# A change to a kernel

A Trainium2 kernel in raw Bass. Each change is traced through the code before it is run; then its result is given, and at the end why.

## The inputs

From the reference program:

~~~python
kernel_name = 'mk_dlrm_tower_d1_rec_r8_702ea5'
~~~

The reference program's inputs, by name, type and shape:

~~~text
r_dense_x: float32 [2048, 128]
ids: int32 [2048, 26]
tbl_0: float32 [1250, 128]
tbl_1: float32 [12500, 128]
tbl_2: float32 [1250, 128]
tbl_3: float32 [125000, 128]
tbl_4: float32 [1250, 128]
tbl_5: float32 [1250, 128]
tbl_6: float32 [1000, 128]
tbl_7: float32 [1000, 128]
tbl_8: float32 [12500, 128]
tbl_9: float32 [1000, 128]
tbl_10: float32 [1000, 128]
tbl_11: float32 [1000, 128]
tbl_12: float32 [1000, 128]
tbl_13: float32 [1250, 128]
tbl_14: float32 [12500, 128]
tbl_15: float32 [1000, 128]
tbl_16: float32 [1000, 128]
tbl_17: float32 [12500, 128]
tbl_18: float32 [12500, 128]
tbl_19: float32 [1000, 128]
tbl_20: float32 [12500, 128]
tbl_21: float32 [1250, 128]
tbl_22: float32 [1000, 128]
tbl_23: float32 [1250, 128]
tbl_24: float32 [1250, 128]
tbl_25: float32 [12500, 128]
W_top1: float32 [479, 512]
b_top1: float32 [512]
W_top2: float32 [512, 256]
b_top2: float32 [256]
W_top3: float32 [256, 1]
~~~

## The kernel

This version passes the check below.

~~~python
from contextlib import ExitStack
import concourse.bass as bass
from concourse import mybir
F32 = mybir.dt.float32
F32R = mybir.dt.float32r
I32 = mybir.dt.int32
I16 = mybir.dt.int16
ALU = mybir.AluOpType
ACT = mybir.ActivationFunctionType
B, D, F = 2048, 128, 26
NF = F + 1
H1, H2 = 512, 256
P = 128
TILE = P
STEP = 2 * TILE
TILES, STEPS = B // TILE, B // STEP
N1, N2 = H1 // P, H2 // P
OH_FIELDS = (6, 7, 9, 10, 11, 12, 15, 16, 19, 22)
OH_ROWS = 1000
NOH = len(OH_FIELDS)
KT = 8
OH_P = OH_ROWS // KT
UNIT = 2
UNITS = NOH // UNIT
FILLS = KT
BUFS = 12
ACT_STEPS, ACT_FILLS = 3, 2
DVE_FILLS = FILLS - ACT_FILLS
RUNS, RUN, PITCH = 3, 171, 172
FILL = RUNS * RUN
assert UNIT * STEP <= FILL and RUN < PITCH
GATHERED = tuple(f for f in range(F) if f not in OH_FIELDS)
NG = len(GATHERED)
NV = NG + 1
SLOT_OF = (F,) + GATHERED + OH_FIELDS
QF = 4
NQ = NG // QF
assert NOH % UNIT == 0 and OH_P * KT == OH_ROWS and OH_P <= P and NG % QF == 0
PIECES = ((0, OH_P // 16 * 16), (OH_P // 16 * 16, OH_P))
RING = 8
FIRST_ORDER = ((0, 0), (1, 0), (0, 1), (0, 2), (1, 1), (0, 3), (0, 4), (1, 2), (1, 3), (1, 4))
FIRST_PLACES = (2, 3, 4, 5, 0, 1, 2, 3, 4, 5)
AHEAD = 4
S4, SM, HALF_P = 4, 2, 64
GROUPS = TILE // S4
BANKG = 8
GBANKS = GROUPS // BANKG
GCOLS = SM * NF
DQ, DB = 4, 3
LAST_D = DQ * DB + 1
LAST_N = NF // DB
KZ = DQ * NF + LAST_N
ROW_J = NF + LAST_D
Z_DMAS = DQ + DB
WRAP = NF - LAST_D
TURN_DMAS = 2 * S4
HALVES = 2
HG, HT = GROUPS // HALVES, TILE // HALVES
assert NF * (NF - 1) // 2 == NF * LAST_D and LAST_N * DB == NF and KZ <= P
def quads_of(tile):
    quads = [(1 + QF * k, QF) for k in range(NQ)]
    if tile == TILES - 1:
        quads[-1:] = [(NG - QF + 1, QF - 1), (NG, 1)]
    return quads
def quad_at(tile, k):
    return sum(len(quads_of(b)) for b in range(tile)) + k
def quad_slot(tile, k):
    return quads_of(tile)[k][0]
def quad_width(tile, k):
    return quads_of(tile)[k][1]
def act_makes(t, h):
    return t < ACT_STEPS and h >= DVE_FILLS
def tower_kernel(nc, x, ids_g, ids_oh, gathered, oh_tables, w1_pairs, w1_dense, w2, w3, b1, b2, out):
    ctx = ExitStack()
    with ctx:
        sb = lambda name, shape, dt=F32: ctx.enter_context(nc.sbuf_tensor(name, shape, dt))
        ps = lambda name, shape: ctx.enter_context(nc.psum_tensor(name, shape, F32))
        sem = lambda name: ctx.enter_context(nc.semaphore(name))
        ident = sb("ident", [P, P])
        row_i = sb("row_i", [P, KT], I32)
        row_of = sb("row_of", [P, KT])
        row_act = sb("row_act", [P, KT])
        tab = sb("tab", [P, NOH, 2, KT, D], F32R)
        NSTAGE = 6
        with nc.sbuf_tensor("stage", [P, NSTAGE, KT * D], F32) as stage:
            pass
        w1_sb = sb("w1_sb", [P, DB + 1, H1])
        w2_sb = sb("w2_sb", [P, N1, H2])
        z = [sb(f"z{e}", [P, 2, S4, DB, GROUPS]) for e in range(2)]
        h1 = sb("h1", [P, N1, STEP])
        h2 = sb("h2", [P, N2, STEP])
        w3_sb = sb("w3_sb", [P, N2])
        b1_sb = sb("b1_sb", [P, N1])
        b2_sb = sb("b2_sb", [P, N2])
        idx = sb("idx", [P, quad_at(TILES, 0), QF], I32)
        xs = [sb(f"xs{e}", [P, STEP]) for e in range(2)]
        rows = [sb(f"rows{r}", [P, QF, D]) for r in range(RING)]
        ids_b = sb("ids_b", [P, UNITS + 1, RUNS, PITCH], I16)
        onehot = [sb(f"onehot{r}", [P, FILL + 1], F32R) for r in range(BUFS)]
        emb = [sb(f"emb{e}", [P, STEP, NF]) for e in range(2)]
        gram = sb("gram", [P, SM, NF, GROUPS])
        y_sb = sb("y_sb", [HALF_P + 1, TILE])
        turn = [nc.dram_tensor(f"turn{u}", (S4 * NF, ROW_J * GROUPS), F32) for u in range(2)]
        ps_t = [ps(f"ps_t{i}", [P, QF, TILE]) for i in range(2)]
        ps_g = [ps(f"ps_g{i}", [P, 512]) for i in range(2)]
        ps_o = [ps(f"ps_o{i}", [P, UNIT, STEP]) for i in range(2)]
        ps_l = [ps(f"ps_l{i}", [P, 2, STEP]) for i in range(2)]
        consts_made = sem("consts_made")
        row_made = sem("row_made")
        row_act_made = sem("row_act_made")
        small_in = sem("small_in")
        idx_in = [sem(f"idx_in{i}") for i in range(2)]
        ids_in = [sem(f"ids_in{i}") for i in range(UNITS + 1)]
        x_in = [sem(f"x_in{u}") for u in range(2)]
        x_kept = sem("x_kept")
        rows_in = [sem(f"rows_in{r}") for r in range(RING)]
        chunk_in = [sem(f"chunk_in{r}") for r in range(NSTAGE)]
        chunk_h = sem("chunk_h")
        chunk_l = sem("chunk_l")
        gram_zeroed = sem("gram_zeroed")
        onehot_made = sem("onehot_made")
        distance_made = sem("distance_made")
        onehot_act = sem("onehot_act")
        onehot_used = sem("onehot_used")
        unit_kept = sem("unit_kept")
        quad_turned = sem("quad_turned")
        quad_kept = sem("quad_kept")
        gram_done = sem("gram_done")
        gram_kept = [sem(f"gram_kept{h}") for h in range(2)]
        turn_out = [sem(f"turn_out{u}") for u in range(2)]
        z_in = [sem(f"z_in{u}") for u in range(2)]
        half_out = [sem(f"half_out{a}") for a in range(HALVES)]
        half_in = [sem(f"half_in{a}") for a in range(HALVES)]
        weights_in = sem("weights_in")
        w1_done = sem("w1_done")
        w1_tail = sem("w1_tail")
        h1_made = sem("h1_made")
        w2_done = sem("w2_done")
        h2_made = sem("h2_made")
        w3_done = sem("w3_done")
        y_made = sem("y_made")
        y_out = sem("y_out")
        block = ctx.enter_context(nc.Block())
        f32 = lambda ap: ap.bitcast(F32)
        def chunk_count(n):
            return 16 * len(PIECES) * (n // NSTAGE + 1)
        def parts_of(n):
            return stage[0:OH_P, n % NSTAGE, :], [tab[0:OH_P, n, part].rearrange("p k d -> p (k d)") for part in range(2)]
        def rows_loaded(tile, k):
            m = quad_at(tile, k)
            return 16 * sum(quad_width(b, c) for b in range(tile + 1) for c in range(len(quads_of(b)))
                            if quad_at(b, c) <= m and quad_at(b, c) % RING == m % RING)
        def unit_at(t, o):
            return FIRST_ORDER.index((t, o)) if t < 2 else len(FIRST_ORDER) + UNITS * (t - 2) + o
        def units_to(t):
            return 1 + max(unit_at(t, o) for s, o in FIRST_ORDER if s == t) if t < 2 else unit_at(t + 1, 0)
        def fill_at(t, o, h):
            return unit_at(t, o) * FILLS + h
        def made_by_act(t, o, h):
            return ACT_FILLS * unit_at(t, o) + h - DVE_FILLS + 1
        def made_by_dve(t, o, h):
            shared = min(unit_at(t, o), unit_at(ACT_STEPS, 0))
            return DVE_FILLS * shared + FILLS * (unit_at(t, o) - shared) + h + 1
        def last_made(t):
            return (DVE_FILLS if t < ACT_STEPS else FILLS) - 1
        def ids_at(t, o):
            return FIRST_PLACES[unit_at(t, o)] if t < 2 else o
        def ids_before(t, o):
            places = [(s, b) for s, b in FIRST_ORDER if ids_at(s, b) == ids_at(t, o) and unit_at(s, b) < unit_at(t, o)]
            return (t - 1, o) if t > 2 else places[-1] if places else None
        def ids_loaded(t, o):
            before = ids_before(t, o)
            return 16 + (ids_loaded(*before) if before else 0)
        def by_vector(e, a, b, c0, c1):
            return emb[e][:, c0:c1, a:b]
        def x_of(t):
            return emb[t % 2][:].rearrange("p (u g s) f -> p u s g f", u=2, s=S4)[:, :, :, :, 0]
        def strip_at(s):
            return HALF_P * (s // SM) + NF * (s % SM), s % SM
        def strip_out(u, s):
            p, c = strip_at(s)
            to = turn[u].ap().rearrange("(s i) n -> s i n", s=S4)
            own = gram[p:p + NF, c].rearrange("p j g -> p (j g)")
            wrap = gram[p + WRAP:p + NF, c].rearrange("p j g -> p (j g)")
            return [(own, to[s, :, 0:NF * GROUPS]), (wrap[:, 0:LAST_D * GROUPS], to[s, WRAP:, NF * GROUPS:])]
        def z_back(tile):
            row = ROW_J * GROUPS
            u, e = tile % 2, tile // 2 % 2
            to = z[e][:, u].rearrange("p s d g -> p s (d g)")
            return [(bass.AP(turn[u], (DB * q + 1) * GROUPS, [[row + GROUPS, NF], [NF * row, S4], [1, DB * GROUPS]]),
                     to[NF * q:NF * (q + 1), :, :]) for q in range(DQ)] + [
                    (bass.AP(turn[u], LAST_D * GROUPS + LAST_N * blk * (row + GROUPS),
                             [[row + GROUPS, LAST_N], [NF * row, S4], [1, GROUPS]]),
                     z[e][DQ * NF:KZ, u, :, blk, :]) for blk in range(DB)]
        def half_out_to(a, s):
            p, c = strip_at(s)
            size = NF * HG
            row = ROW_J * HG
            at = (a * S4 + s) * NF * row
            flat = gram[0:P].rearrange("p s j g -> p (s j g)")[:, (SM * a + c) * size:(SM * a + c + 1) * size]
            return [(flat[p:p + NF, :], bass.AP(turn[1], at, [[row, NF], [1, size]])),
                    (flat[p + WRAP:p + NF, 0:LAST_D * HG], bass.AP(turn[1], at + WRAP * row + size, [[row, LAST_D], [1, LAST_D * HG]]))]
        def z_half(a):
            size = S4 * DB * HG
            return z[(STEPS - 1) % 2][:, 1].rearrange("p s d g -> p (s d g)")[:, size * a:size * (a + 1)]
        def half_back(a):
            row = ROW_J * HG
            at = a * S4 * NF * row
            to = z_half(a).rearrange("p (s n) -> p s n", s=S4)
            blocks = z_half(a).rearrange("p (s d g) -> p s d g", s=S4, d=DB)
            return [(bass.AP(turn[1], at + (DB * q + 1) * HG, [[row + HG, NF], [NF * row, S4], [1, DB * HG]]),
                     to[NF * q:NF * (q + 1), :, :]) for q in range(DQ)] + [
                    (bass.AP(turn[1], at + LAST_D * HG + LAST_N * blk * (row + HG), [[row + HG, LAST_N], [NF * row, S4], [1, HG]]),
                     blocks[DQ * NF:KZ, :, blk, :]) for blk in range(DB)]
        def tail_cols(part):
            return slice(0, TILE) if part == 0 else slice(TILE + HT * (part - 1), TILE + HT * part)
        def tail_chunk(part, n):
            if part == 0:
                return ps_o[0][:].rearrange("p a b -> p (a b)")[:, TILE * n:TILE * (n + 1)]
            if part == 1:
                return (ps_o[1], ps_t[0])[n // 2][:, n % 2, 0:HT]
            return ps_g[n // 2][:, HT * (n % 2):HT * (n % 2 + 1)]
        def tail_h2(part, n):
            return ps_t[1][:, n, 0:HT] if part == 2 else ps_l[0][:, n, tail_cols(part)]
        def tail_y(part):
            return HALF_P * (part > 0), slice(0, TILE) if part == 0 else slice(HT * (part - 1), HT * part)
        def gram_of(tile, h):
            if tile < TILES - 1:
                return gram[0:P].rearrange("p s j g -> p (s j) g")[:, :, BANKG * h:BANKG * (h + 1)]
            a, k = h * BANKG // HG, h % (HG // BANKG)
            return gram[0:P].rearrange("p s j g -> p (s j g)").rearrange("p (a n g) -> p a n g", a=HALVES, g=HG)[
                :, a, :, BANKG * k:BANKG * (k + 1)]
        def products_of(h):
            return ps_g[h % 2][0:P, 0:BANKG * GCOLS].rearrange("p (g c) -> p c g", c=GCOLS)
        @block.gpsimd
        def _(pool):
            nc.gpsimd.memset(ident[:], 0.0).then_inc(consts_made, 1)
            nc.gpsimd.iota(row_i[:], pattern=[[1, KT]], base=0, channel_multiplier=KT).then_inc(consts_made, 1)
            pool.wait_ge(consts_made, 2)
            nc.gpsimd.affine_select(out=ident[:], in_=ident[:], compare_op=ALU.not_equal, fill=1.0, base=0,
                                    pattern=[[-1, P]], channel_multiplier=1).then_inc(consts_made, 1)
            def gather(tile, k):
                m = quad_at(tile, k)
                if m >= RING:
                    pool.wait_ge(quad_turned, m - RING + 1)
                for i in range(quad_width(tile, k)):
                    f = SLOT_OF[quad_slot(tile, k) + i]
                    nc.gpsimd.indirect_dma_start(
                        out=rows[m % RING][:, i, :], out_offset=None,
                        in_=gathered[GATHERED.index(f)],
                        in_offset=bass.IndirectOffsetOnAxis(ap=idx[:, m, i:i + 1], axis=0),
                    ).then_inc(rows_in[m % RING], 16)
            for tile in range(TILES):
                if tile < 2:
                    pool.wait_ge(idx_in[tile], 16)
                for k in range(len(quads_of(tile))):
                    gather(tile, k)
        @block.sync
        def _(sp):
            def load_x(t):
                if t >= 2:
                    sp.wait_ge(w1_done, 2 * (t - 1))
                sp.dma_start(xs[t % 2][:], x[t]).then_inc(x_in[t % 2], 16)
            def load_ids(t, o):
                before = ids_before(t, o)
                if before:
                    sp.wait_ge(onehot_made, made_by_dve(*before, last_made(before[0])))
                    if act_makes(before[0], FILLS - 1):
                        sp.wait_ge(onehot_act, made_by_act(*before, FILLS - 1))
                i = ids_at(t, o)
                sp.dma_start(ids_b[:, i], ids_oh[t, o].partition_broadcast(P)).then_inc(ids_in[i], 16)
            def load_chunk(n):
                if n >= AHEAD:
                    sp.wait_ge(chunk_l, n - AHEAD + 1)
                rows_of = oh_tables[n].rearrange("(p k) d -> p (k d)", k=KT)
                for a, b in PIECES:
                    sp.dma_start(stage[a:b, n % NSTAGE, :], rows_of[a:b, :]).then_inc(chunk_in[n % NSTAGE], 16)
            def load_weights():
                sp.dma_start(w1_sb[0:KZ, 0:DB, :], w1_pairs).then_inc(weights_in, 16)
                sp.dma_start(w1_sb[:, DB, :], w1_dense).then_inc(weights_in, 16)
                sp.dma_start(w2_sb[:], w2).then_inc(weights_in, 16)
            def spread(tile):
                u = tile % 2
                for h in range(2):
                    sp.wait_ge(gram_kept[h], GBANKS // 2 * (tile + 1))
                if tile >= 2:
                    sp.wait_ge(z_in[u], Z_DMAS * 16 * (tile // 2))
                for s in range(S4):
                    for src, to in strip_out(u, s):
                        sp.dma_start(to, src).then_inc(turn_out[u], 16)
            def fetch_z(tile):
                u = tile % 2
                t = tile // 2
                if t >= 2:
                    sp.wait_ge(w1_done, 2 * (t - 1))
                sp.wait_ge(turn_out[u], TURN_DMAS * 16 * (tile // 2 + 1))
                for src, to in z_back(tile):
                    sp.dma_start(to, src).then_inc(z_in[u], 16)
            def store_y(t):
                sp.wait_ge(y_made, t + 1)
                for u in range(2):
                    sp.dma_start(out.rearrange("b o -> o b")[:, STEP * t + TILE * u:STEP * t + TILE * (u + 1)],
                                 y_sb[HALF_P * u:HALF_P * u + 1, :]).then_inc(y_out, 16)
            def spread_half(a):
                for h in range(2):
                    sp.wait_ge(gram_kept[h], GBANKS // 2 * (TILES - 1) + a + 1)
                sp.wait_ge(z_in[1], Z_DMAS * 16 * (STEPS - 1))
                for s in range(S4 // 2):
                    for src, to in half_out_to(a, s):
                        sp.dma_start(to, src).then_inc(half_out[a], 16)
            def fetch_half(a):
                sp.wait_ge(w1_done, 2 * (STEPS - 2))
                sp.wait_ge(half_out[a], TURN_DMAS * 16)
                for src, to in half_back(a)[:DQ]:
                    sp.dma_start(to, src).then_inc(half_in[a], 16)
            def store_tail(part):
                sp.wait_ge(y_made, STEPS + part)
                p, cols = tail_y(part)
                to = tail_cols(part)
                a = STEP * (STEPS - 1)
                sp.dma_start(out.rearrange("b o -> o b")[:, a + to.start:a + to.stop], y_sb[p:p + 1, cols]).then_inc(y_out, 16)
            sp.dma_start(idx[:, 0:NQ, :], ids_g[:, 0:NQ, :]).then_inc(idx_in[0], 16)
            for n in range(AHEAD):
                load_chunk(n)
            load_ids(*FIRST_ORDER[4])
            load_ids(*FIRST_ORDER[5])
            load_chunk(4)
            sp.dma_start(idx[:, NQ:, :], ids_g[:, NQ:, :]).then_inc(idx_in[1], 16)
            load_x(0)
            load_chunk(5)
            load_chunk(6)
            load_ids(*FIRST_ORDER[6])
            load_chunk(7)
            load_ids(*FIRST_ORDER[7])
            load_chunk(8)
            load_ids(*FIRST_ORDER[8])
            load_chunk(9)
            load_ids(*FIRST_ORDER[9])
            for dst, src in ((b1_sb, b1), (b2_sb, b2), (w3_sb, w3)):
                sp.dma_start(dst[:], src).then_inc(small_in, 16)
            load_x(1)
            load_ids(2, 0)
            spread(0)
            load_ids(2, 1)
            load_ids(2, 2)
            sp.wait_ge(chunk_l, NOH)
            fetch_z(0)
            load_weights()
            load_ids(2, 3)
            load_ids(2, 4)
            for t in range(1, STEPS):
                spread(2 * t - 1)
                fetch_z(2 * t - 1)
                if t == STEPS - 1:
                    store_y(t - 2)
                if t + 2 < STEPS:
                    load_ids(t + 2, 0)
                    load_ids(t + 2, 1)
                    load_ids(t + 2, 2)
                spread(2 * t)
                fetch_z(2 * t)
                if t + 1 < STEPS:
                    load_x(t + 1)
                if t + 2 < STEPS:
                    load_ids(t + 2, 3)
                    load_ids(t + 2, 4)
                if t + 2 < STEPS:
                    store_y(t - 1)
            spread_half(0)
            spread_half(1)
            fetch_half(0)
            store_y(STEPS - 2)
            fetch_half(1)
            for part in range(1 + HALVES):
                store_tail(part)
            sp.wait_ge(y_out, 32 * (STEPS - 1) + 16 * (1 + HALVES))
        @block.scalar
        def _(act):
            def chunk(n):
                act.wait_ge(chunk_in[n % NSTAGE], chunk_count(n))
                at, (hi, _) = parts_of(n)
                nc.scalar.copy(hi, at).then_inc(chunk_h, 1)
            def make(t, o):
                act.wait_ge(ids_in[ids_at(t, o)], ids_loaded(t, o))
                for h in range(DVE_FILLS, FILLS):
                    n = fill_at(t, o, h)
                    if n >= BUFS:
                        act.wait_ge(onehot_used, n - BUFS + 1)
                    nc.scalar.activation(onehot[n % BUFS][0:OH_P, 0:FILL].rearrange("p (a b) -> p a b", a=RUNS),
                                         ids_b[0:OH_P, ids_at(t, o), :, 0:RUN], ACT.Abs, bias=row_act[0:OH_P, h:h + 1], scale=-1.0
                                         ).then_inc(distance_made, 1)
                for h in range(DVE_FILLS, FILLS):
                    to = onehot[fill_at(t, o, h) % BUFS][0:OH_P, 0:FILL]
                    act.wait_ge(distance_made, made_by_act(t, o, h))
                    nc.scalar.activation(to, f32(to), ACT.Relu, bias=1.0, scale=-1.0).then_inc(onehot_act, 1)
            def keep_unit(t, o):
                n = unit_at(t, o)
                act.wait_ge(onehot_used, fill_at(t, o, FILLS - 1) + 1)
                a = NV + UNIT * o
                nc.scalar.copy(by_vector(t % 2, a, a + UNIT, 0, STEP), ps_o[n % 2][:].rearrange("p f b -> p b f")).then_inc(unit_kept, 1)
            def keep_quad(tile, k):
                m = quad_at(tile, k)
                a, b = quad_slot(tile, k), quad_slot(tile, k) + quad_width(tile, k)
                cols = TILE * (tile % 2)
                act.wait_ge(quad_turned, m + 1)
                nc.scalar.copy(by_vector(tile // 2 % 2, a, b, cols, cols + TILE), ps_t[m % 2][:, 0:b - a, :].rearrange("p f b -> p b f")
                               ).then_inc(quad_kept, 1)
            def keep_bank(tile, h):
                if tile and h == 1:
                    act.wait_ge(turn_out[(tile - 1) % 2], TURN_DMAS * 16 * ((tile + 1) // 2))
                act.wait_ge(gram_done, GBANKS * tile + h + 1)
                nc.scalar.copy(gram_of(tile, h), products_of(h)).then_inc(gram_kept[h % 2], 1)
            def keep_gram(tile):
                for h in range(1, GBANKS, 2):
                    keep_bank(tile, h)
            def spread_half(a):
                for h in range(2):
                    act.wait_ge(gram_kept[h], GBANKS // 2 * (TILES - 1) + a + 1)
                act.wait_ge(z_in[1], Z_DMAS * 16 * (STEPS - 1))
                for s in range(S4 // 2, S4):
                    for src, to in half_out_to(a, s):
                        act.dma_start(to, src).then_inc(half_out[a], 16)
            def fetch_half(a):
                act.wait_ge(half_out[a], TURN_DMAS * 16)
                for src, to in half_back(a)[DQ:]:
                    act.dma_start(to, src).then_inc(half_in[a], 16)
            def layer1(t, bank):
                act.wait_ge(w1_done, 2 * t + bank + 1)
                for i in range(2):
                    n = 2 * bank + i
                    nc.scalar.activation(h1[:, n, :], ps_l[bank][:, i, :], ACT.Relu, bias=b1_sb[:, n:n + 1]
                                         ).then_inc(h1_made, 1)
            def layer2(t):
                act.wait_ge(w2_done, t + 1)
                if t:
                    act.wait_ge(w3_done, t)
                for n in range(N2):
                    last = nc.scalar.activation(h2[:, n, :], ps_l[0][:, n, :], ACT.Relu, bias=b2_sb[:, n:n + 1])
                last.then_inc(h2_made, 1)
            def tail_layer1(part):
                for half in range(2):
                    act.wait_ge(w1_tail, 2 * part + (half if part else 1) + 1)
                    for n in range(2 * half, 2 * half + 2):
                        nc.scalar.activation(h1[:, n, tail_cols(part)], tail_chunk(part, n), ACT.Relu,
                                             bias=b1_sb[:, n:n + 1]).then_inc(h1_made, 1)
            def tail_layer2(part):
                act.wait_ge(w2_done, STEPS + part)
                act.wait_ge(w3_done, STEPS - 1)
                for n in range(N2):
                    last = nc.scalar.activation(h2[:, n, tail_cols(part)], tail_h2(part, n), ACT.Relu, bias=b2_sb[:, n:n + 1])
                last.then_inc(h2_made, 1)
            def keep_x(t):
                act.wait_ge(x_in[t % 2], 16 * (t // 2 + 1))
                nc.scalar.copy(x_of(t), xs[t % 2][:].rearrange("p (u s g) -> p u s g", s=S4, g=GROUPS)).then_inc(x_kept, 1)
            for t, o in FIRST_ORDER[:4]:
                act.dma_start(ids_b[:, ids_at(t, o)], ids_oh[t, o].partition_broadcast(P)).then_inc(ids_in[ids_at(t, o)], 16)
            act.wait_ge(consts_made, 2)
            nc.scalar.activation(row_act[:], row_i[:], ACT.Abs).then_inc(row_act_made, 1)
            act.wait_ge(row_act_made, 1)
            make(0, 0)
            chunk(0)
            chunk(1)
            chunk(2)
            make(1, 0)
            chunk(3)
            keep_unit(0, 0)
            keep_quad(0, 0)
            chunk(4)
            make(0, 1)
            keep_unit(1, 0)
            keep_quad(0, 1)
            chunk(5)
            make(0, 2)
            keep_x(0)
            keep_unit(0, 1)
            keep_quad(0, 2)
            chunk(6)
            make(1, 1)
            keep_unit(0, 2)
            keep_quad(0, 3)
            chunk(7)
            make(0, 3)
            keep_unit(1, 1)
            keep_quad(1, 0)
            chunk(8)
            make(0, 4)
            keep_unit(0, 3)
            keep_quad(1, 1)
            chunk(9)
            make(1, 2)
            keep_unit(0, 4)
            keep_quad(1, 2)
            make(1, 3)
            keep_unit(1, 2)
            keep_gram(0)
            keep_quad(1, 3)
            make(1, 4)
            keep_unit(1, 3)
            keep_gram(1)
            make(2, 0)
            keep_unit(1, 4)
            act.wait_ge(small_in, 48)
            for t in range(1, STEPS - 1):
                a, b = 2 * t, 2 * t + 1
                shared = t + 1 < ACT_STEPS
                keep_x(t)
                keep_quad(a, 0)
                if shared:
                    make(t + 1, 1)
                keep_unit(t + 1, 0)
                keep_quad(a, 1)
                if shared:
                    make(t + 1, 2)
                keep_unit(t + 1, 1)
                keep_quad(a, 2)
                if shared:
                    make(t + 1, 3)
                keep_unit(t + 1, 2)
                keep_quad(a, 3)
                layer1(t - 1, 0)
                layer1(t - 1, 1)
                keep_gram(a)
                keep_quad(b, 0)
                if shared:
                    make(t + 1, 4)
                keep_unit(t + 1, 3)
                keep_quad(b, 1)
                keep_quad(b, 2)
                layer2(t - 1)
                keep_quad(b, 3)
                if t < STEPS - 2:
                    keep_unit(t + 1, 4)
                    keep_gram(b)
                else:
                    keep_gram(b)
                    keep_unit(t + 1, 4)
            t, a, b = STEPS - 1, TILES - 2, TILES - 1
            keep_x(t)
            for k in range(NQ):
                keep_quad(a, k)
            keep_gram(a)
            layer1(t - 1, 0)
            layer1(t - 1, 1)
            keep_quad(b, 0)
            keep_quad(b, 1)
            layer2(t - 1)
            keep_quad(b, 2)
            keep_quad(b, 3)
            keep_quad(b, 4)
            keep_bank(b, 1)
            spread_half(0)
            keep_bank(b, 3)
            spread_half(1)
            fetch_half(0)
            tail_layer1(0)
            fetch_half(1)
            tail_layer2(0)
            tail_layer1(1)
            tail_layer1(2)
            tail_layer2(1)
            tail_layer2(2)
        @block.vector
        def _(dve):
            def chunk(n):
                dve.wait_ge(chunk_h, n + 1)
                at, (hi, lo) = parts_of(n)
                nc.vector.tensor_tensor(lo, at, f32(hi), ALU.subtract).then_inc(chunk_l, 1)
            def make(t, o, h):
                n = fill_at(t, o, h)
                if act_makes(t, h):
                    return
                if h == 0:
                    dve.wait_ge(ids_in[ids_at(t, o)], ids_loaded(t, o))
                if n >= BUFS:
                    dve.wait_ge(onehot_used, n - BUFS + 1)
                nc.vector.tensor_scalar(onehot[n % BUFS][0:OH_P, 0:FILL].rearrange("p (a b) -> p a b", a=RUNS),
                                        ids_b[0:OH_P, ids_at(t, o), :, 0:RUN], row_of[0:OH_P, h:h + 1], None, ALU.is_equal
                                        ).then_inc(onehot_made, 1)
            def makes(t, first, end):
                if t < STEPS:
                    for n in range(first, end):
                        make(t, n // FILLS, n % FILLS)
            def makes_of(n, first, end):
                t, o = FIRST_ORDER[n]
                makes(t, FILLS * o + first, FILLS * o + end)
            def keep_bank(tile, h):
                if tile and h == 0:
                    dve.wait_ge(turn_out[(tile - 1) % 2], TURN_DMAS * 16 * ((tile + 1) // 2))
                dve.wait_ge(gram_done, GBANKS * tile + h + 1)
                nc.vector.tensor_copy(gram_of(tile, h), products_of(h)).then_inc(gram_kept[h % 2], 1)
            def keep_gram(tile):
                for h in range(0, GBANKS, 2):
                    keep_bank(tile, h)
            def keep_y(t):
                dve.wait_ge(w3_done, t + 1)
                if t:
                    dve.wait_ge(y_out, 32 * t)
                for u in range(2):
                    last = by_item(u)
                last.then_inc(y_made, 1)
            def by_item(u):
                p = HALF_P * u
                return nc.vector.tensor_copy(y_sb[p:p + 1, :].rearrange("p (g s) -> p s g", s=S4),
                                             ps_l[1][p:p + 1, 0, 0:TILE].rearrange("p (s g) -> p s g", s=S4))
            def keep_tail(part):
                dve.wait_ge(w3_done, STEPS + part)
                if part == 0:
                    dve.wait_ge(y_out, 32 * (STEPS - 1))
                p, cols = tail_y(part)
                nc.vector.tensor_copy(y_sb[p:p + 1, cols].rearrange("p (g s) -> p s g", s=S4),
                                      ps_l[1][p:p + 1, 0, cols].rearrange("p (s g) -> p s g", s=S4)).then_inc(y_made, 1)
            dve.wait_ge(consts_made, 2)
            nc.vector.tensor_copy(row_of[:], row_i[:]).then_inc(row_made, 1)
            for i in range(2):
                nc.vector.memset(ps_g[i][:], 0.0).then_inc(gram_zeroed, 1)
            dve.wait_ge(row_made, 1)
            ALL = UNITS * FILLS
            makes_of(0, 0, DVE_FILLS)
            chunk(0)
            makes_of(1, 0, 2)
            chunk(1)
            makes_of(1, 2, 4)
            chunk(2)
            makes_of(1, 4, DVE_FILLS)
            chunk(3)
            makes_of(2, 0, DVE_FILLS)
            chunk(4)
            makes_of(3, 0, 3)
            chunk(5)
            makes_of(3, 3, DVE_FILLS)
            makes_of(4, 0, DVE_FILLS)
            chunk(6)
            makes_of(5, 0, 3)
            chunk(7)
            makes_of(5, 3, DVE_FILLS)
            chunk(8)
            makes_of(6, 0, 3)
            chunk(9)
            makes_of(6, 3, DVE_FILLS)
            makes_of(7, 0, DVE_FILLS)
            makes_of(8, 0, 2)
            keep_bank(0, 0)
            makes_of(8, 2, 4)
            keep_bank(0, 2)
            makes_of(8, 4, DVE_FILLS)
            makes_of(9, 0, 4)
            keep_bank(1, 0)
            makes_of(9, 4, DVE_FILLS)
            keep_bank(1, 2)
            makes(2, 0, BUFS)
            for t in range(1, STEPS - 1):
                a, b = 2 * t, 2 * t + 1
                makes(t + 1, BUFS, 4 * FILLS)
                keep_gram(a)
                makes(t + 1, 4 * FILLS, ALL)
                makes(t + 2, 0, FILLS)
                if t < STEPS - 2:
                    keep_y(t - 1)
                    keep_gram(b)
                    makes(t + 2, FILLS, BUFS)
                else:
                    keep_gram(b)
                    keep_y(t - 1)
            t, a, b = STEPS - 1, TILES - 2, TILES - 1
            keep_gram(a)
            keep_gram(b)
            keep_y(t - 1)
            for part in range(1 + HALVES):
                keep_tail(part)
        @block.tensor
        def _(pe):
            def unit(t, o):
                n = unit_at(t, o)
                if n >= 2:
                    pe.wait_ge(unit_kept, n - 1)
                if t < 2:
                    pe.wait_ge(chunk_l, UNIT * (o + 1))
                for h in range(FILLS):
                    m = fill_at(t, o, h)
                    if act_makes(t, h):
                        pe.wait_ge(onehot_act, made_by_act(t, o, h))
                    else:
                        pe.wait_ge(onehot_made, made_by_dve(t, o, h))
                    for j in range(UNIT):
                        for part in range(2):
                            last = nc.tensor.matmul(
                                ps_o[n % 2][:, j, :], tab[0:OH_P, UNIT * o + j, part, h, :],
                                onehot[m % BUFS][0:OH_P, STEP * j:STEP * (j + 1)], start=(h, j, part) == (0, 0, 0),
                                stop=(h, j, part) == (KT - 1, UNIT - 1, 1), skip_group_check=True)
                    last.then_inc(onehot_used, 1)
            def first_unit():
                for j in range(UNIT):
                    for part in range(2):
                        pe.wait_ge((chunk_h, chunk_l)[part], j + 1)
                        for h in range(FILLS):
                            if j + part == 0:
                                if act_makes(0, h):
                                    pe.wait_ge(onehot_act, made_by_act(0, 0, h))
                                else:
                                    pe.wait_ge(onehot_made, made_by_dve(0, 0, h))
                            last = nc.tensor.matmul(
                                ps_o[0][:, j, :], tab[0:OH_P, j, part, h, :], onehot[h][0:OH_P, STEP * j:STEP * (j + 1)],
                                start=(j, part, h) == (0, 0, 0), stop=(j, part, h) == (UNIT - 1, 1, FILLS - 1),
                                skip_group_check=True)
                            if (j, part) == (UNIT - 1, 1):
                                last.then_inc(onehot_used, 1)
            def quad(tile, k):
                m = quad_at(tile, k)
                if m >= 2:
                    pe.wait_ge(quad_kept, m - 1)
                pe.wait_ge(rows_in[m % RING], rows_loaded(tile, k))
                for i in range(quad_width(tile, k)):
                    last = nc.tensor.transpose(ps_t[m % 2][:, i, :], rows[m % RING][:, i, :], ident[:])
                last.then_inc(quad_turned, 1)
            def products(tile):
                t, cols = tile // 2, TILE * (tile % 2)
                pe.wait_ge(quad_kept, quad_at(tile + 1, 0))
                pe.wait_ge(unit_kept, units_to(t))
                pe.wait_ge(x_kept, t + 1)
                for h in range(GBANKS):
                    if tile or h >= 2:
                        pe.wait_ge(gram_kept[h % 2], (GBANKS * tile + h) // 2)
                    for g in range(BANKG):
                        b = cols + S4 * (BANKG * h + g)
                        for q in range(S4 // SM):
                            v = emb[t % 2][:, b + SM * q:b + SM * (q + 1), :].rearrange("p b f -> p (b f)")
                            last = nc.tensor.matmul(ps_g[h % 2][HALF_P * q:HALF_P * q + GCOLS, GCOLS * g:GCOLS * (g + 1)],
                                                    v, v, start=True, stop=True)
                    last.then_inc(gram_done, 1)
            def w1_part(n, blk):
                return w1_sb[0:P if blk == DB else KZ, blk, P * n:P * (n + 1)]
            def z_part(t, blk, a, b):
                return z[t % 2][0:KZ, a:b, :, blk, :].rearrange("p u s g -> p (u s) g")
            def layer1(t, bank):
                if bank == 0:
                    for u in range(2):
                        pe.wait_ge(z_in[u], Z_DMAS * 16 * (t + 1))
                    if t:
                        pe.wait_ge(h2_made, t)
                    else:
                        pe.wait_ge(weights_in, 48)
                elif t:
                    pe.wait_ge(y_made, t)
                for i in range(2):
                    for blk in range(DB):
                        nc.tensor.matmul(ps_l[bank][:, i, :], w1_part(2 * bank + i, blk), z_part(t, blk, 0, 2),
                                         start=blk == 0, stop=False)
                    last = nc.tensor.matmul(ps_l[bank][:, i, :], w1_part(2 * bank + i, DB), xs[t % 2][:],
                                            start=False, stop=True)
                last.then_inc(w1_done, 1)
            def tail_x(part):
                if part == 2:
                    for h in range(2):
                        pe.wait_ge(gram_kept[h], GBANKS // 2 * TILES)
                v = xs[(STEPS - 1) % 2][:, 0:TILE]
                if part:
                    v = xs[(STEPS - 1) % 2][:, TILE:].rearrange("p (s a g) -> p a s g", s=S4, a=HALVES)[:, part - 1]
                for n in range(N1):
                    nc.tensor.matmul(tail_chunk(part, n), w1_part(n, DB), v, start=n == 0 or (part > 0 and n == 2), stop=False,
                                     skip_group_check=True)
            def tail_z(part):
                if part == 0:
                    pe.wait_ge(z_in[0], Z_DMAS * 16 * STEPS)
                else:
                    pe.wait_ge(half_in[part - 1], Z_DMAS * 16)
                for n in range(N1):
                    for blk in range(DB):
                        v = z_part(STEPS - 1, blk, 0, 1)
                        if part:
                            v = z_half(part - 1).rearrange("p (s d g) -> p s d g", s=S4, d=DB)[0:KZ, :, blk, :]
                        last = nc.tensor.matmul(tail_chunk(part, n), w1_part(n, blk), v,
                                                start=False, stop=blk == DB - 1, skip_group_check=True)
                    if n % 2:
                        last.then_inc(w1_tail, 1)
            def layer2(t):
                for c in range(N1):
                    pe.wait_ge(h1_made, N1 * t + max(c + 1, 2))
                    for n in range(N2):
                        last = nc.tensor.matmul(ps_l[0][:, n, :], w2_sb[:, c, P * n:P * (n + 1)], h1[:, c, :],
                                                start=(c, n) == (0, 0), stop=(c, n) == (N1 - 1, N2 - 1),
                                                skip_group_check=True)
                last.then_inc(w2_done, 1)
            def tail_layer2(part):
                if part < 2:
                    pe.wait_ge(h2_made, STEPS - 1 + part)
                for c in range(N1):
                    pe.wait_ge(h1_made, N1 * (STEPS - 1 + part) + c + 1)
                    for n in range(N2):
                        last = nc.tensor.matmul(tail_h2(part, n), w2_sb[:, c, P * n:P * (n + 1)], h1[:, c, tail_cols(part)],
                                                start=(c, n) == (0, 0), stop=(c, n) == (N1 - 1, N2 - 1),
                                                skip_group_check=True)
                last.then_inc(w2_done, 1)
            def layer3(t):
                pe.wait_ge(h2_made, t + 1)
                for n in range(N2):
                    for u in range(2):
                        last = nc.tensor.matmul(ps_l[1][HALF_P * u:HALF_P * u + 1, 0, 0:TILE], w3_sb[:, n:n + 1],
                                                h2[:, n, TILE * u:TILE * (u + 1)], start=n == 0, stop=n == N2 - 1,
                                                skip_group_check=True)
                last.then_inc(w3_done, 1)
            def tail_layer3(part):
                pe.wait_ge(h2_made, STEPS + part)
                pe.wait_ge(y_made, STEPS - 1 + part)
                p, cols = tail_y(part)
                for n in range(N2):
                    last = nc.tensor.matmul(ps_l[1][p:p + 1, 0, cols], w3_sb[:, n:n + 1], h2[:, n, tail_cols(part)],
                                            start=n == 0, stop=n == N2 - 1, skip_group_check=True)
                last.then_inc(w3_done, 1)
            pe.wait_ge(consts_made, 3)
            pe.wait_ge(gram_zeroed, 2)
            first_unit()
            quad(0, 0)
            unit(1, 0)
            quad(0, 1)
            unit(0, 1)
            quad(0, 2)
            unit(0, 2)
            quad(0, 3)
            unit(1, 1)
            quad(1, 0)
            unit(0, 3)
            quad(1, 1)
            unit(0, 4)
            quad(1, 2)
            unit(1, 2)
            products(0)
            quad(1, 3)
            unit(1, 3)
            products(1)
            unit(1, 4)
            pe.wait_ge(small_in, 48)
            for t in range(1, STEPS - 1):
                a, b = 2 * t, 2 * t + 1
                quad(a, 0)
                unit(t + 1, 0)
                quad(a, 1)
                unit(t + 1, 1)
                quad(a, 2)
                unit(t + 1, 2)
                quad(a, 3)
                layer1(t - 1, 0)
                layer1(t - 1, 1)
                products(a)
                quad(b, 0)
                unit(t + 1, 3)
                quad(b, 1)
                quad(b, 2)
                layer2(t - 1)
                quad(b, 3)
                if t < STEPS - 2:
                    unit(t + 1, 4)
                    layer3(t - 1)
                    products(b)
                else:
                    products(b)
                    unit(t + 1, 4)
                    layer3(t - 1)
            t, a, b = STEPS - 1, TILES - 2, TILES - 1
            for k in range(NQ):
                quad(a, k)
            products(a)
            layer1(t - 1, 0)
            layer1(t - 1, 1)
            quad(b, 0)
            quad(b, 1)
            layer2(t - 1)
            quad(b, 2)
            tail_x(0)
            quad(b, 3)
            quad(b, 4)
            products(b)
            layer3(t - 1)
            tail_z(0)
            tail_x(1)
            tail_x(2)
            tail_layer2(0)
            tail_z(1)
            tail_layer3(0)
            tail_z(2)
            tail_layer2(1)
            tail_layer2(2)
            tail_layer3(1)
            tail_layer3(2)
def kernel(**inputs):
    import numpy as np
    import concourse.bacc as bacc
    from concourse.bass_utils import run_bass_kernel_spmd
    arrays = {name: np.ascontiguousarray(a) for name, a in inputs.items()}
    ids = arrays.pop("ids")
    assert ids.dtype == np.int32 and max(OH_ROWS, 1) < 1 << 15
    low = ids.view(np.int16).reshape(B, F, 2)[:, list(OH_FIELDS), 0]
    low = low.reshape(STEPS, STEP, NOH).transpose(0, 2, 1).reshape(STEPS, UNITS, UNIT * STEP)
    low = np.pad(low, ((0, 0), (0, 0), (0, FILL - UNIT * STEP))).reshape(STEPS, UNITS, RUNS, RUN)
    arrays["ids_oh"] = np.ascontiguousarray(np.pad(low, ((0, 0), (0, 0), (0, 0), (0, PITCH - RUN))))
    quads = [(tile, k) for tile in range(TILES) for k in range(len(quads_of(tile)))]
    arrays["ids_g"] = np.ascontiguousarray(np.stack(
        [np.pad(ids[TILE * tile:TILE * (tile + 1), list(SLOT_OF[quad_slot(tile, k):quad_slot(tile, k) + quad_width(tile, k)])],
                ((0, 0), (0, QF - quad_width(tile, k)))) for tile, k in quads], axis=1))
    x = arrays.pop("r_dense_x").reshape(STEPS, 2, GROUPS, S4, D)
    arrays["x"] = np.ascontiguousarray(x.transpose(0, 4, 1, 3, 2).reshape(STEPS, D, STEP))
    w1 = arrays.pop("W_top1")
    pairs = NF * (NF - 1) // 2
    row = np.zeros((NF, NF), np.int64)
    a, b = np.triu_indices(NF, k=1)
    row[a, b] = row[b, a] = np.arange(pairs)
    vec = np.array(SLOT_OF)
    laid = np.zeros((KZ, DB, H1), w1.dtype)
    for blk in range(DB):
        for q in range(DQ):
            i = np.arange(NF)
            laid[q * NF + i, blk] = w1[row[vec[i], vec[(i + DB * q + blk + 1) % NF]]]
        i = LAST_N * blk + np.arange(LAST_N)
        laid[DQ * NF:, blk] = w1[row[vec[i], vec[(i + LAST_D) % NF]]]
    arrays["w1_pairs"] = laid
    arrays["w1_dense"] = np.ascontiguousarray(w1[pairs:])
    arrays["w2"] = np.ascontiguousarray(arrays.pop("W_top2").reshape(N1, P, H2).transpose(1, 0, 2))
    arrays["w3"] = np.ascontiguousarray(arrays.pop("W_top3").reshape(N2, P).T)
    arrays["b1"] = np.ascontiguousarray(arrays.pop("b_top1").reshape(N1, P).T)
    arrays["b2"] = np.ascontiguousarray(arrays.pop("b_top2").reshape(N2, P).T)
    nc = bacc.Bacc("TRN2", target_bir_lowering=False, num_devices=1, dynamic_dma_scratch_size=8192)
    ap = {name: nc.dram_tensor(name, a.shape, mybir.dt.from_np(a.dtype), kind="ExternalInput").ap()
          for name, a in arrays.items()}
    out = nc.dram_tensor("y", (B, 1), F32, kind="ExternalOutput").ap()
    tower_kernel(nc, ap["x"], ap["ids_g"], ap["ids_oh"], [ap[f"tbl_{f}"] for f in GATHERED],
                 [ap[f"tbl_{f}"] for f in OH_FIELDS], ap["w1_pairs"], ap["w1_dense"],
                 ap["w2"], ap["w3"], ap["b1"], ap["b2"], out)
    return run_bass_kernel_spmd(nc, [arrays], core_ids=[0]).results[0]["y"]
~~~

## The check

Each version is built for the chip and then run in the instruction-level simulator with its race detector on. The run must end, and the outputs must be finite and agree with the reference within bounds. A version can fail by a data race, a semaphore race, a deadlock, NaN or inf, wrong values, a read of memory that it has not written, or a refusal by the build. The simulator fills memory that was never written with NaN and refuses most reads of bytes that still belong to an earlier tile. The race detector takes semaphore waits and drains, with what follows from them, as order. Queue order serves between TensorE's matmuls and transposes, except in the row-tile case below; on another engine it does not order a compute instruction's write after an earlier compute instruction's read, whatever the distance. It also counts as data races, when nothing orders them, two engines on one PSUM bank and 32-partition quadrant, reads included; two matmuls from different row tiles of one tiling mode into one bank and quadrant; and two Pool instructions in which different Q7 cores both read or both write the same 16 partitions, the cores being counted from each operand's start partition. A wait on an engine's compute instruction covers its earlier compute instructions. Most reads of SBUF or PSUM bytes last written under another tensor's name are refused, padding included.

## Change 1, to the kernel above

~~~diff
--- before.py
+++ after.py
@@ -135,6 +135,7 @@
         w1_done = sem("w1_done")
         w1_tail = sem("w1_tail")
         h1_made = sem("h1_made")
+        h1_dve = sem("h1_dve")
         w2_done = sem("w2_done")
         h2_made = sem("h2_made")
         w3_done = sem("w3_done")
@@ -322,6 +323,8 @@
             sp.dma_start(idx[:, 0:NQ, :], ids_g[:, 0:NQ, :]).then_inc(idx_in[0], 16)
             for n in range(AHEAD):
                 load_chunk(n)
+                if n + 1 < AHEAD:
+                    load_ids(*FIRST_ORDER[n + 1])
             load_ids(*FIRST_ORDER[4])
             load_ids(*FIRST_ORDER[5])
             load_chunk(4)
@@ -438,7 +441,7 @@
                     last = nc.scalar.activation(h2[:, n, :], ps_l[0][:, n, :], ACT.Relu, bias=b2_sb[:, n:n + 1])
                 last.then_inc(h2_made, 1)
             def tail_layer1(part):
-                for half in range(2):
+                for half in range(1 if part == HALVES else 2):
                     act.wait_ge(w1_tail, 2 * part + (half if part else 1) + 1)
                     for n in range(2 * half, 2 * half + 2):
                         nc.scalar.activation(h1[:, n, tail_cols(part)], tail_chunk(part, n), ACT.Relu,
@@ -452,8 +455,7 @@
             def keep_x(t):
                 act.wait_ge(x_in[t % 2], 16 * (t // 2 + 1))
                 nc.scalar.copy(x_of(t), xs[t % 2][:].rearrange("p (u s g) -> p u s g", s=S4, g=GROUPS)).then_inc(x_kept, 1)
-            for t, o in FIRST_ORDER[:4]:
-                act.dma_start(ids_b[:, ids_at(t, o)], ids_oh[t, o].partition_broadcast(P)).then_inc(ids_in[ids_at(t, o)], 16)
+            act.dma_start(ids_b[:, ids_at(0, 0)], ids_oh[0, 0].partition_broadcast(P)).then_inc(ids_in[ids_at(0, 0)], 16)
             act.wait_ge(consts_made, 2)
             nc.scalar.activation(row_act[:], row_i[:], ACT.Abs).then_inc(row_act_made, 1)
             act.wait_ge(row_act_made, 1)
@@ -602,6 +604,11 @@
                 p = HALF_P * u
                 return nc.vector.tensor_copy(y_sb[p:p + 1, :].rearrange("p (g s) -> p s g", s=S4),
                                              ps_l[1][p:p + 1, 0, 0:TILE].rearrange("p (s g) -> p s g", s=S4))
+            def last_layer1():
+                dve.wait_ge(w1_tail, 2 * HALVES + 2)
+                for n in range(2, N1):
+                    nc.vector.tensor_scalar(h1[:, n, tail_cols(HALVES)], tail_chunk(HALVES, n), b1_sb[:, n:n + 1], 0.0,
+                                            ALU.add, ALU.max).then_inc(h1_dve, 1)
             def keep_tail(part):
                 dve.wait_ge(w3_done, STEPS + part)
                 if part == 0:
@@ -665,8 +672,10 @@
             keep_gram(a)
             keep_gram(b)
             keep_y(t - 1)
-            for part in range(1 + HALVES):
-                keep_tail(part)
+            keep_tail(0)
+            last_layer1()
+            keep_tail(1)
+            keep_tail(2)
         @block.tensor
         def _(pe):
             def unit(t, o):
@@ -784,7 +793,12 @@
                 if part < 2:
                     pe.wait_ge(h2_made, STEPS - 1 + part)
                 for c in range(N1):
-                    pe.wait_ge(h1_made, N1 * (STEPS - 1 + part) + c + 1)
+                    if part < HALVES:
+                        pe.wait_ge(h1_made, N1 * (STEPS - 1 + part) + c + 1)
+                    elif c >= 2:
+                        pe.wait_ge(h1_dve, c - 1)
+                    else:
+                        pe.wait_ge(h1_made, N1 * (STEPS - 1 + part) + c + 1)
                     for n in range(N2):
                         last = nc.tensor.matmul(tail_h2(part, n), w2_sb[:, c, P * n:P * (n + 1)], h1[:, c, tail_cols(part)],
                                                 start=(c, n) == (0, 0), stop=(c, n) == (N1 - 1, N2 - 1),
~~~

### Trace

1. The hunks in order.
- H1: new semaphore `h1_dve`.
- H2: the sync queue now loads ids for `FIRST_ORDER[1..3]` between chunks 0 to 3; touches `ids_b`, `ids_in`.
- H3: ACT `tail_layer1(2)` runs only `half = 0`; touches `h1`, `ps_g[0]`, `w1_tail`, `h1_made`.
- H4: ACT loads ids only for (0,0).
- H5: DVE `last_layer1` reads `ps_g[1]` and `b1_sb`, writes `h1[:, 2:4, ...]`, waits on `w1_tail`, increments `h1_dve`.
- H6: DVE tail order becomes `keep_tail(0)`, `last_layer1()`, `keep_tail(1)`, `keep_tail(2)`.
- H7: PE `tail_layer2(2)` waits on `h1_dve` for c = 2, 3.

2. H2 and H4, places and counts. `FIRST_ORDER[0..3]` = (0,0), (1,0), (0,1), (0,2), with `FIRST_PLACES` 2, 3, 4, 5. The loop runs n = 0, 1, 2 with `n + 1 < AHEAD`, so entries 1, 2, 3 load on SP and entry 0 on ACT; all four still load once. `ids_before` is None for each, since no earlier unit uses that place, so `load_ids` has no wait and cannot block SP. Each raises its own `ids_in[3]`, `[4]`, `[5]` to 16, which equals `ids_loaded`. Readers wait on those values as before.

3. H2, semaphore reuse. Can the second load on `ids_in[3]` fill the first wait? The next load at place 3 is (1,2), with before = (1,0). It waits on `onehot_made` and `onehot_act` for (1,0), and those makes followed `ids_in[3] >= 16`. The second DMA is thus issued after the first landed. Places 4 and 5 close in the same manner, through (1,3) after (0,1) and (1,4) after (0,2). Place 2 keeps ACT's first load and SP's (0,4) load behind the makes of (0,0). The removed ACT DMAs carried no waits.

4. H3, counts. STEPS = 8, N1 = 4, HALVES = 2. `layer1` for t = 0..6 gives `h1_made` = 28; tail part 0 gives 32, part 1 gives 36, part 2 now gives 38 instead of 40. PE part 2 waits `4*9 + c + 1` = 37, 38 for c = 0, 1, both reached. For c = 2, 3 it waits `h1_dve >= 1, 2`, matching n = 2, 3. No other line waits for 39 or 40. `tail_z` increments `w1_tail` at n = 1, 3 per part, in all 6; DVE waits `2*2 + 2` = 6, attached to the last matmul of `tail_z(2)`. The Trainium skill, "TensorE: Matmul & The Clock Gate", states that matmuls complete in program order, so 6 covers the n = 2 and n = 3 groups.

5. H5, PSUM banks. `tail_chunk(2, n)` = `ps_g[n // 2][:, 64*(n % 2):...]`: n = 0, 1 lie in `ps_g[0]`, n = 2, 3 in `ps_g[1]`. Each `ps_g` is [128, 512] fp32, 2 KiB, one bank. ACT reads `ps_g[0]` after `w1_tail >= 5`; DVE reads `ps_g[1]` after 6: different banks. Does any other engine touch `ps_g[1]` unordered? The last earlier access is ACT `keep_bank(15, 3)`. PE `tail_x(2)` waits `gram_kept[h] >= 2*16` = 32 for both h, and `tail_z(2)` follows on PE, so the ACT read precedes `w1_tail` = 6. After `tail_z(2)` PE writes only `ps_l[0]`, `ps_t[1]`, `ps_l[1]`. With half 1 removed, ACT no longer reads `ps_g[1]` in the tail. The bank belongs to DVE alone at that point.

6. H5, the write to `h1[:, 2:4, 192:256]`. `tail_cols(2)` = slice(128 + 64, 128 + 128). The earlier reader of these columns is PE `layer2(6)`, which precedes `tail_z(2)` on PE and so is complete at `w1_tail` = 6. The earlier writer is ACT `layer1(6, 1)`, at `h1_made` 27, 28; `layer2(6)` waited `24 + max(c+1, 2)` up to 28. `tail_layer2(0)` reads columns 0:128 and `tail_layer2(1)` reads 128:192, both disjoint. ACT concurrently writes n = 0, 1 at 192:256 or part 1 at 128:192, also disjoint. The later reader is PE part 2, behind `h1_dve`.

7. H5, the read of `b1_sb`. DVE never waits on `small_in`; is its first read of `b1_sb` ordered after the DMA? PE executes `pe.wait_ge(small_in, 48)` before its main loop, and 48 is all three DMAs of 16 each. `tail_z(2)` comes later on PE and increments `w1_tail`, which DVE waits on. The check counts waits with what follows from them, so the DMA write precedes the read, under the same name `b1_sb`.

8. H5, legality and values. The instruction has one tensor input in PSUM, a pointer scalar `b1_sb[:, n:n + 1]` in SBUF, an immediate 0.0, and an fp32 SBUF output. The Trainium skill, "PSUM — Partial Sum Buffer", allows VectorE one PSUM tensor input and does not count pointer scalars. Shapes are [128, 64] in and out, all starting at partition 0, so no quadrant mismatch arises. max(x + b, 0) equals Relu with bias. `h1` is plain F32, as its matmul reads it. The accumulation flags in `tail_x` and `tail_z` are untouched: `start` at n = 0 and n = 2 opens each bank.

9. H6, deadlock. DVE order: `keep_tail(0)` needs `w3_done >= 8` and `y_out >= 224`, then `last_layer1` needs `w1_tail >= 6`, then `keep_tail(1)` needs `w3_done >= 9`. PE order: `tail_layer3(0)`, `tail_z(2)`, `tail_layer2(1)`, `tail_layer2(2)`, `tail_layer3(1)`, `tail_layer3(2)`.
- `tail_layer3(0)` needs `y_made >= 7` from `keep_y(6)`, ahead of `keep_tail(0)`, and gives `w3_done` = 8.
- `y_out >= 224` needs `store_y(6)` on SP, placed after `fetch_half(0)` and needing only `y_made >= 7`. None of these depend on `h1_dve`.
- `tail_z(2)` needs `half_in[1] >= 112` from SP `fetch_half(1)` (after `store_y(6)`) and ACT `fetch_half(1)` (after `tail_layer1(0)`); neither needs `keep_tail`.
- `tail_layer2(2)` then gets `h1_dve` = 2, and 38 from ACT, whose order is `tail_layer1(1)`, `tail_layer1(2)`, `tail_layer2(1)`, `tail_layer2(2)`.
- `tail_layer3(1)` needs `h2_made >= 9` and `y_made >= 8`, the latter from `keep_tail(0)`. `keep_tail(1)` follows, giving 9 for `tail_layer3(2)`.
Every wait is met by an instruction placed earlier in the chain; no cycle forms.

10. Waits lost with H3. ACT no longer waits `w1_tail >= 6`. Its next instructions are `tail_layer2(1)`, waiting `w2_done >= 9`, and `tail_layer2(2)`, waiting 10; both increments come after `tail_z(2)` on PE, so the lost wait is implied. PE no longer waits for ACT at 39 and 40. Its part-2 write goes to `ps_t[1]`, last read by ACT `keep_quad(15, 3)` (m = 63) ahead of `tail_layer1(2)`; the wait for 37 at c = 0 covers it.

11. DVE neighbours. `keep_tail(0)` reads `ps_l[1]` and writes `y_sb`; `last_layer1` shares no bytes with it or with `keep_tail(1)`. The two new instructions write different n and read different columns. DVE's own earlier `ps_g[1]` memset is ordered through `gram_zeroed`. One more semaphore leaves the total near 60, against the 256 on the core, of which some are reserved.

12. Weighing. No fault was found. The riskiest new accesses are DVE's read of `ps_g[1]`, closed by `dve.wait_ge(w1_tail, 2 * HALVES + 2)` together with the `gram_kept` waits in `tail_x(2)`, and its read of `b1_sb`, closed through `pe.wait_ge(small_in, 48)`. The version is expected to pass.

Verdict before the run: it passes the check (chance of passing: 91 in 100).

### Result

The version passed the check.

## Why change 1 passed

A near version failed with a data race:

~~~text
PsumBankConflict: PSUM bank conflict (core 0): Activation READ(ps_g0) and the earlier DVE READ(ps_g0) both use PSUM bank 2, partitions 0-31, and nothing orders them: the earlier instruction is DVE instruction #351 and engine Activation is only synchronized with DVE instructions through #349.
[cut]
~~~

From that version to this one (the hunks that bear on the fault; 5 others are left out):

~~~diff
--- before.py
+++ after.py
@@ -443,7 +442,7 @@
                 last.then_inc(h2_made, 1)
             def tail_layer1(part):
-                for half in range(2):
+                for half in range(1 if part == HALVES else 2):
                     act.wait_ge(w1_tail, 2 * part + (half if part else 1) + 1)
-                    for n in range(2 * half, 2 * half + (1 if part == HALVES else 2)):
+                    for n in range(2 * half, 2 * half + 2):
                         nc.scalar.activation(h1[:, n, tail_cols(part)], tail_chunk(part, n), ACT.Relu,
                                              bias=b1_sb[:, n:n + 1]).then_inc(h1_made, 1)
@@ -607,14 +606,8 @@
                                              ps_l[1][p:p + 1, 0, 0:TILE].rearrange("p (s g) -> p s g", s=S4))
             def last_layer1():
-                for half in range(2):
-                    n = 2 * half + 1
-                    dve.wait_ge(w1_tail, 2 * HALVES + half + 1)
+                dve.wait_ge(w1_tail, 2 * HALVES + 2)
+                for n in range(2, N1):
                     nc.vector.tensor_scalar(h1[:, n, tail_cols(HALVES)], tail_chunk(HALVES, n), b1_sb[:, n:n + 1], 0.0,
                                             ALU.add, ALU.max).then_inc(h1_dve, 1)
-            def last_layer2():
-                dve.wait_ge(w2_done, STEPS + HALVES)
-                n = N2 - 1
-                nc.vector.tensor_scalar(h2[:, n, tail_cols(HALVES)], tail_h2(HALVES, n), b2_sb[:, n:n + 1], 0.0,
-                                        ALU.add, ALU.max).then_inc(h2_dve, 1)
             def keep_tail(part):
                 dve.wait_ge(w3_done, STEPS + part)
~~~

The weakest place was the split of the last part's layer-1 activations between ScalarE and VectorE. `tail_chunk(2, n)` is `ps_g[n // 2][:, HT * (n % 2):...]`, and each `ps_g` is [128, 512] fp32, one 2 KiB bank. So n = 0, 1 share `ps_g[0]` and n = 2, 3 share `ps_g[1]`.

This version splits along that boundary. `range(1 if part == HALVES else 2)` leaves ACT n = 0, 1, and `for n in range(2, N1)` gives DVE n = 2, 3, behind `w1_tail >= 6`. ACT's earlier read of `ps_g[1]` in `keep_bank(b, 3)` is covered by the `gram_kept` waits for 32 in `tail_x(2)`.

The near version split by parity: ACT took n = 0, 2 and DVE took `n = 2 * half + 1`. Both engines read `ps_g[0]` after `w1_tail >= 5`, with no wait between them. The message names an Activation read and a DVE read of `ps_g0` in bank 2, likely n = 0 and n = 1. Their columns, 0:64 and 64:128, are disjoint.

The rule is the check's: two engines on one bank and quadrant conflict, reads included. The Trainium skill, "PSUM — Partial Sum Buffer", reports that pairing raising a collision error on trn2 even at disjoint columns. This version on a chip: not run.

The trace in hindsight. Step 5 decided it: it mapped n = 0, 1 to `ps_g[0]` and n = 2, 3 to `ps_g[1]`, and ordered ACT's last `ps_g[1]` read through the `gram_kept` waits for 32.

Step 12 is incomplete in one clause: "No fault was found" stands, but it gives the `w1_tail` wait and the `gram_kept` waits as what closes DVE's read of `ps_g[1]`. Those order it after PE and after `keep_bank(b, 3)` only; `range(1 if part == HALVES else 2)` is what keeps ACT's `tail_layer1(2)` off that bank.

The pass settles, for the simulator, that the build accepts the `tensor_scalar` operands of step 8 and that the chain through `small_in` in step 7 counts as order. No step rested on left-out lines.

To carry over. When PSUM evacuation is divided between ScalarE and VectorE, map each index to its bank and 32-partition quadrant, and check that each engine gets whole banks or quadrants or that a wait orders the two; disjoint columns and read-only access do not separate them.
